# A change to a kernel

A Trainium2 kernel in raw Bass. Each change is traced through the code before it is run; then its result is given, and at the end why.

## The inputs

From the reference program:

~~~python
kernel_name = 'mk_adaln_d1_jaxref_r8_02c83b'
~~~

The reference program's inputs, by name, type and shape:

~~~text
L0_attn_x: float32 [2, 512, 512]
L0_attn_wq: float32 [512, 4096]
L0_attn_wk: float32 [512, 1024]
L0_attn_wv: float32 [512, 1024]
L0_attn_wo: float32 [4096, 512]
L0_ffn_w12: float32 [1024, 512]
L0_ffn_b12: float32 [1024]
L0_ffn_w3: float32 [512, 512]
L0_ffn_b3: float32 [512]
L0_c: float32 [2, 512]
L0_wmod: float32 [512, 3072]
~~~

## The kernel

This version passes the check below. Parts that the changes do not touch are left out, as marked.

~~~python
import concourse.bass as bass
from concourse import mybir
from contextlib import ExitStack
import numpy as np
B, T, HID = 2, 512, 512
H, KV, HD = 32, 8, 128
FF = 512
P = 128
TT = T // P
KC = HID // P
REP = H // KV
EPS = 1e-5
SCALE = 1.0 / float(np.sqrt(HD))
MASKED = -1.0e30
HIGHEST = 3.0e38
SLOTS = B * TT
ORDER = [0, 3, 1, 2]
QT = 4
W32 = P // QT
HALF = HD // 2
PLACES = [2, 4]
CHUNKS = {0: [(0, 1)], 1: [(0, 2)], 2: [(0, 2), (2, 3)], 3: [(0, 2), (2, 4)]}
CHUNKS_BEFORE = [sum(len(CHUNKS[ORDER[r]]) for r in range(s)) for s in range(TT + 1)]
CHUNKS_UNIT = CHUNKS_BEFORE[TT]
ROPE_FIRST = 6
ROPE_GROUP = 10
UNITS = [(u // B, u % B) for u in range(B * (KV - 2))] + [(KV - 2, 0), (KV - 1, 0), (KV - 1, 1), (KV - 2, 1)]
LOAD = [sum(UNITS[v][0] != UNITS[v - 1][0] for v in range(1, u + 1)) for u in range(len(UNITS))]
F_ROWS = 3 * KC
F_SLOTS = [TT * (u + 2) - 2 for u in range(F_ROWS)]
MOVES = 16 * QT
def adaln_block(nc, x, wq, wk, wv, wo, w12, b12, w3, b3, c, wmod, cos_t, sin_t, mask_t, ident_t, out):
    f32, f32r, i32 = mybir.dt.float32, mybir.dt.float32r, mybir.dt.int32
    ALU, ACT = mybir.AluOpType, mybir.ActivationFunctionType
    x_tiles = x.rearrange("b (i p) f -> p (b i) f", p=P)
    out_tiles = out.rearrange("b (i p) f -> p (b i) f", p=P)
    wq_v = wq.rearrange("(k p) n -> p k n", p=P)
    wk_v = wk.rearrange("(k p) n -> p k n", p=P)
    wv_v = wv.rearrange("(k p) n -> p k n", p=P)
    wo_v = wo.rearrange("(h p) n -> p h n", p=P)
    wmod_v = wmod.rearrange("(p k) n -> p k n", p=P)
    w12_v = w12.rearrange("(m p) k -> p m k", p=P)
    w3_v = w3.rearrange("(n p) m -> p n m", p=P)
    spread = nc.dram_tensor("spread_dram", (2, QT, W32, REP, T), f32).ap()
    v_dram = nc.dram_tensor("v_dram", (P, QT, P), f32).ap()
    f_dram = nc.dram_tensor("f_dram", (2, F_ROWS, HID, P), f32).ap()
    gates_dram = nc.dram_tensor("gates_dram", (2, B, HID), f32).ap()
    st = ExitStack()
    with st:
        def sb(name, shape, dt=f32):
            return st.enter_context(nc.sbuf_tensor(name, shape, dt))
        def over(name, shape, dt=f32):
            with nc.sbuf_tensor(name, shape, dt) as t:
                return t
        def sem(name):
            return st.enter_context(nc.semaphore(name))
        cos_sb = sb("cos_sb", [P, T])
        sin_sb = sb("sin_sb", [P, T])
        mask_sb = sb("mask_sb", [P, T])
        ident = sb("ident", [P, P])
        acc = sb("acc", [P, B * TT, HID])
        hT = [sb(f"hT_{s}", [P, KC, B * T], f32r) for s in ("hi", "lo")]
        x4_e1 = over("x4_e1", [P, KC, HID])
        wq_hi_sb = sb("wq_hi_sb", [P, KC, REP * HD], f32r)
        wq_raw = over("wq_raw", [P, KC, REP * HD])
        wq_s = [wq_hi_sb, sb("wq_lo_sb", [P, KC, REP * HD], f32r)]
        x_ring = over("x_ring", [P, TT, HID])
        wk_hi_sb = sb("wk_hi_sb", [P, KC, HD], f32r)
        wk_raw = over("wk_raw", [P, KC, HD])
        wk_s = [wk_hi_sb, sb("wk_lo_sb", [P, KC, HD], f32r)]
        wv_hi_sb = sb("wv_hi_sb", [P, KC, HD], f32r)
        wv_raw = over("wv_raw", [P, KC, HD])
        wv_s = [wv_hi_sb, sb("wv_lo_sb", [P, KC, HD], f32r)]
        wmod_sb = over("wmod_sb", [P, 6, KC, HID])
        wo_hi_sb = sb("wo_hi_sb", [P, REP, HID], f32r)
        wo_raw = over("wo_raw", [P, REP, HID])
        wo_s = [wo_hi_sb, sb("wo_lo_sb", [P, REP, HID], f32r)]
        y_tmp = over("y_tmp", [P, TT, HID])
        attn = [sb(f"attn_{s}", [P, 2, REP * P], f32r) for s in ("hi", "lo")]
        pT, pT_raw = [[None, None], [None, None]], [None, None]
        for par in range(2):
            shape = [P, REP, PLACES[par], P]
            pT[0][par] = sb(f"pT_hi{par}", shape, f32r)
            pT_raw[par] = over(f"pT_raw{par}", shape)
            pT[1][par] = sb(f"pT_lo{par}", shape, f32r)
        wmod_blocks = [wmod_sb[:, (3, 5, 4, 0, 1, 2)[m], :, :] for m in range(6)]
        gate_k = over("gate_k", [P, B, HID])
        kT = [[None, None], [None, None]]
        k_both = [sb(f"k_both{b}", [P, 2, T], f32r) for b in range(B)]
        for b in range(B):
            for s in range(2):
                kT[s][b] = k_both[b][:, s, :]
        v_s = [sb(f"v_{s}", [P, B, TT, HD], f32r) for s in ("hi", "lo")]
        qT = [[None, None], [None, None]]
        x4_e0, x4_y0 = None, None
        for half in range(2):
            for s in range(2):
                if half == 0:
                    home = over(f"x4_{('e0', 'y0')[s]}", [P, KC, HID])
                    x4_e0, x4_y0 = (home, None) if s == 0 else (x4_e0, home)
                qT[s][half] = sb(f"qT_{s}{half}", [P, T // W32, REP, W32], f32r)
        probs = [sb(f"probs{par}", [P, PLACES[par], QT, QT, W32]) for par in range(2)]
        turned = sb("turned", [P, QT, TT, P])
        rope_tmp = sb("rope_tmp", [P, 2, 2, T])
        f_raw = over("f_raw", [P, HID])
        f_hi_sb = sb("f_hi_sb", [P, HID], f32r)
        gate_a0 = over("gate_a0", [P, HID])
        f_blocks = over("f_blocks", [P, HID])
        f_lo_sb = sb("f_lo_sb", [P, HID], f32r)
        cT = sb("cT", [P, B, KC])
        c_exp = sb("c_exp", [P, B, KC])
        c_silu = sb("c_silu", [P, B, KC])
        mod = sb("mod", [P, 6 * KC, B])
        one_plus = sb("one_plus", [P, 2 * KC, B])
        b12T = sb("b12T", [P, 2 * FF // P])
        neg_b1 = sb("neg_b1", [P, FF // P])
        stats = sb("stats", [P, B * TT, 6])
        moments = sb("moments", [P, B * TT, 2])
        rstd = sb("rstd", [P, B * TT, 1])
        var_eps = sb("var_eps", [P, B * TT, 1])
        newton = sb("newton", [P, B * TT, 1])
        shift = sb("shift", [P, B * TT, 1])
        neg_max = sb("neg_max", [P, 2, QT])
        row_sum = sb("row_sum", [P, 2, QT])
        row_inv = sb("row_inv", [P, 2, QT])
        def bank(name):
            return st.enter_context(nc.psum_tensor(name, [P, 512], f32))
        s_banks = [bank(f"s_bank{i}") for i in range(QT)]
        q_bank, x_bank, o_bank, out_bank = bank("q_bank"), bank("x_bank"), bank("o_bank"), bank("out_bank")
        ident_in, tables_in, c_in, b_in = sem("ident_in"), sem("tables_in"), sem("c_in"), sem("b_in")
        mask_in, h_hi_act = sem("mask_in"), sem("h_hi_act")
        x_in, wmod_in = [sem(f"x_in{i}") for i in range(3)], [sem(f"wmod_in{m}") for m in range(6)]
        wmod_half_in = [sem(f"wmod_half_in{m}") for m in range(2)]
        wq_in = [sem(f"wq_in{h}") for h in range(REP)]
        wk_in, wv_in, wo_in = sem("wk_in"), sem("wv_in"), sem("wo_in")
        wq_hi, wq_lo, wk_hi, wk_lo = sem("wq_hi"), sem("wq_lo"), sem("wk_hi"), sem("wk_lo")
        wv_hi, wv_lo, wo_hi = sem("wv_hi"), sem("wv_lo"), sem("wo_hi")
        wo_lo, wo_lo_dve = sem("wo_lo"), sem("wo_lo_dve")
        dve_chain, zeros_made = sem("dve_chain"), sem("zeros_made")
        mod_rows, mod_rows_copied = sem("mod_rows"), sem("mod_rows_copied")
        c_exped, c_ready, mod_made, mod_read, mod_ready = (
            sem("c_exped"), sem("c_ready"), sem("mod_made"), sem("mod_read"), sem("mod_ready"))
        stats_made, moments_ready, norm_ready = sem("stats_made"), sem("moments_ready"), sem("norm_ready")
        x_normed, x_turned = [sem(f"x_normed{b}") for b in range(B)], sem("x_turned")
        h_ready, h_hi, h_lo = ([sem(f"h_{s}{b}") for b in range(B)] for s in ("ready", "hi", "lo"))
        k_proj, q_proj, roped, rope_sum, rope_hi, rope_lo = (
            sem("k_proj"), sem("q_proj"), sem("roped"), sem("rope_sum"), sem("rope_hi"), sem("rope_lo"))
        v_proj, v_turned, v_out, v_in, v_hi, v_lo = (
            sem("v_proj"), sem("v_turned"), sem("v_out"), sem("v_in"), sem("v_hi"), sem("v_lo"))
        scores_ready, rows_maxed, exp_done, inv_ready, probs_normed = (
            sem("scores_ready"), sem("rows_maxed"), sem("exp_done"), sem("inv_ready"), sem("probs_normed"))
        blocks_turned, blocks_out, pT_in = sem("blocks_turned"), sem("blocks_out"), [sem(f"pT_in{par}") for par in range(2)]
        pT_hi, pT_lo, scores_masked = sem("pT_hi"), sem("pT_lo"), sem("scores_masked")
        attn_done, attn_hi, attn_lo = sem("attn_done"), sem("attn_hi"), sem("attn_lo")
        wo_made, wo_added = sem("wo_made"), sem("wo_added")
        w12_in, w3_in = [sem(f"w12_in{i}") for i in range(KC)], sem("w3_in")
        f_in, f_turned, f_hi, f_lo, f_out = sem("f_in"), sem("f_turned"), sem("f_hi"), sem("f_lo"), sem("f_out")
        gates_made, gates_out, gate_in = sem("gates_made"), sem("gates_out"), [sem(f"gate_in{a}") for a in range(3)]
        xr_in = [sem(f"xr_in{i}") for i in range(TT)]
        x_gated, x_joined, out_gated, x1_normed, h2_turned, h2_ready, h2_hi, h2_lo = (
            sem("x_gated"), sem("x_joined"), sem("out_gated"), sem("x1_normed"), sem("h2_turned"), sem("h2_ready"),
            [sem(f"h2_hi{b}") for b in range(B)], [sem(f"h2_lo{b}") for b in range(B)])
        b3_in, gate_b3, x1_b3, up_made, e_exped, e_made, x4_made, x4_hi, x4_lo = (
            sem("b3_in"), sem("gate_b3"), sem("x1_b3"), sem("up_made"), sem("e_exped"), sem("e_made"), sem("x4_made"), sem("x4_hi"),
            sem("x4_lo"))
        down_made, down_gated, y_made, y_made_pool, y_stored = (
            sem("down_made"), sem("down_gated"), sem("y_made"), sem("y_made_pool"), sem("y_stored"))
        w12T = [hT[s][:, :, :].rearrange("p k t -> p (k t)") for s in range(2)]
        qT_flat = [[qT[s][half][:, :, :, :].rearrange("p (k t) h w -> p k (t h w)", k=KC) for half in range(2)] for s in range(2)]
        w3T = [qT_flat[s][1] for s in range(2)]
        h2T = [[wq_s[s][:, :, :], wo_s[s][:, :, :]] for s in range(2)]
        h2_tmp = [wq_raw, wo_raw]
        x4 = [[qT_flat[s][0], wq_s[s][:, :, :]] for s in range(2)]
        x4_e, x4_y = [x4_e0, x4_e1], [x4_y0, wq_raw]
        xn2 = rope_tmp[:, :, :, :].rearrange("p s c t -> p (s c) t")
        gate_w = [[gate_a0[:, :], sin_sb[:, :]], [gate_k[:, b, :] for b in range(B)]]
        b3_w = f_raw[:, :]
        v_blocks = turned[:, :, 0, :].rearrange("p c (i x) -> p i c x", x=W32)
        v_rows = turned[:, :, 0, :].rearrange("p a (i x) -> p i a x", x=W32)
        v_parts = [v_s[s][:, :, :, :].rearrange("p b i (a x) -> p b i a x", x=W32) for s in range(2)]
        gate_b3_w = [cos_sb[:, :], b3_w]
        p_flat = [probs[par][:, :, :, :, :].rearrange("p a c q s -> p (a c q s)") for par in range(2)]
        turned_flat = turned[:, :, :, :].rearrange("p c a t -> p (c a t)")
        zeros = p_flat[0][:, 0:T]
        MODS, TURNED = [0, 1, 3, 4, 5, 2], [0, 1, 3, 4]
        mod_banks = [q_bank, out_bank, out_bank, s_banks[3], q_bank, x_bank]
        mod_row = [rope_tmp[0:B, 0, 0, :], rope_tmp[0:B, 0, 1, :], f_raw[0:B, :], f_raw[0:B, :], f_blocks[0:B, :], f_blocks[0:B, :]]
        h_tmp = [[p_flat[1][:, k * T:(k + 1) * T] for k in range(KC)], [turned_flat[:, k * T:(k + 1) * T] for k in range(KC)]]
        ln2_banks = [[q_bank, x_bank, q_bank, x_bank], [q_bank, x_bank, out_bank, o_bank]]
        up_banks = [(q_bank, x_bank), (s_banks[0], s_banks[1]), (s_banks[2], s_banks[3]), (q_bank, x_bank)]
        up_banks += [(q_bank, x_bank), (out_bank, o_bank), (s_banks[2], s_banks[3]), (s_banks[0], s_banks[1])]
        down_banks = [[s_banks[2], s_banks[3], s_banks[0], s_banks[1]], [q_bank, x_bank, out_bank, o_bank]]
        rope_banks = [x_bank, q_bank, out_bank, q_bank, out_bank, out_bank]
        POOL_SUMS = (1, 2)
        PARTS = [(0, 0), (0, 1), (1, 0)]
        def need(eng, s, per, g, off):
            if isinstance(g, int):
                if per * g + off > 0:
                    eng.wait_ge(s, per * g + off)
            elif per + off > 0:
                eng.wait_ge(s, g * per + off)
            else:
                assert per * (KV - 2) + off <= 0
        def tile_of(s):
            return ORDER[s % TT]
        def width(s, t):
            return W32 * (QT * tile_of(s) + t + 1)
        def rope_q_at(s):
            return s + (s > 0) + (s > TT)
        def rope_k_at(s):
            return rope_q_at(s) + 1
        def chunks_to(s):
            return CHUNKS_UNIT * (s // TT) + CHUNKS_BEFORE[s % TT]
        def query_of(s):
            u = (s + 5) // 4
            return u // 2, u % 2, u % 2, (s + 5) % 4
        def rope_rows(n, dims):
            rows = rope_tmp[:, n % 2, 0, :]
            return rows if dims == 2 else rows.rearrange("p (t w) -> p t w", w=W32)
        def row_tile(n):
            return TT * (n // TT) + ORDER[n % TT]
        def x_row(n):
            return f_raw[:, :] if n < 2 else x_ring[:, (n + 2) % TT, :]
        def w12_block(s, k, u):
            return w12T[s][:, (KC * u + k) * P:(KC * u + k + 1) * P]
        def w3_columns(s, m):
            return w3T[s].rearrange("p n (m c) -> p n m c", c=P)[:, :, m, :]
        def fresh(v):
            return 0 < v < len(UNITS) and LOAD[v] != LOAD[v - 1]
        def makes_v(g, s):
            return s == TT - 1 if g == KV - 1 else s % TT == 2
        def batch_of(v):
            return UNITS[v][1]
        def f_row_at(g, s):
            m = SLOTS * g + s
            return F_SLOTS.index(m) if m in F_SLOTS else None
        def slot_rows(par, t, n):
            return probs[par][:, :, :, t, :].rearrange("p a c s -> p (a c) s")[:, n[0]:n[1], :]
        def prob_rows(s, t):
            i, par = tile_of(s), s % 2
            first = QT * (PLACES[par] - 1 - i)
            return slot_rows(par, t, (first, first + QT * i + t + 1))
        block = st.enter_context(nc.Block())
        @block.sync
        def _(sp):
            def load_wmod(m, part=slice(0, KC), done=None):
                sp.dma_start(wmod_blocks[m][:, part, :],
                             wmod_v[:, part, m * HID:(m + 1) * HID]).then_inc(done or wmod_in[m], 16)
            def load_wmod_halves(m):
                load_wmod(m, slice(0, KC // 2), wmod_half_in[m])
                load_wmod(m, slice(KC // 2, KC))
            def load_wq(g, h):
                at = g * (REP * HD) + h * HD
                sp.dma_start(wq_raw[:, :, h * HD:(h + 1) * HD], wq_v[:, :, at:at + HD]).then_inc(wq_in[h], 16)
            def load_wk(g):
                sp.dma_start(wk_raw[:, :, :], wk_v[:, :, g * HD:(g + 1) * HD]).then_inc(wk_in, 16)
            def load_wv(g):
                sp.dma_start(wv_raw[:, :, :], wv_v[:, :, g * HD:(g + 1) * HD]).then_inc(wv_in, 16)
            def load_wo(g):
                sp.dma_start(wo_raw[:, :, :], wo_v[:, g * REP:(g + 1) * REP, :]).then_inc(wo_in, 16)
            def blocks_to_dram(g, s):
                par, i = s % 2, tile_of(s)
                need(sp, blocks_turned, SLOTS, g, s + 1)
                need(sp, pT_in[par], 16 * TT, g, 16 * (s // 2))
                for h in range(REP):
                    sp.dma_start(spread[par, :, :, h, 0:(i + 1) * P].rearrange("c s n -> s c n"),
                                 turned[W32 * h:W32 * (h + 1), :, TT - 1 - i:, :].rearrange("p c a t -> p c (a t)")
                                 ).then_inc(blocks_out, 16)
            def blocks_to_keys(g, s):
                par, i = s % 2, tile_of(s)
                need(sp, blocks_out, MOVES * SLOTS, g, MOVES * (s + 1))
                need(sp, attn_done, SLOTS, g, s - 1)
                sp.dma_start(pT_raw[par][:, :, PLACES[par] - 1 - i:, :].rearrange("p h a t -> p h (a t)"),
                             spread[par, :, :, :, 0:(i + 1) * P].rearrange("c s h n -> (c s) h n")).then_inc(pT_in[par], 16)
            load_wmod_halves(0)
            for i in range(2):
                sp.dma_start(acc[:, 2 * i:2 * i + 2, :], x_tiles[:, 2 * i:2 * i + 2, :]).then_inc(x_in[i], 16)
            load_wmod_halves(1)
            load_wk(0)
            for h in range(2):
                load_wq(0, h)
            sp.dma_start(acc[:, TT:2 * TT, :], x_tiles[:, TT:2 * TT, :]).then_inc(x_in[2], 16)
            for h in range(2, REP):
                load_wq(0, h)
            for dst, src in ((cos_sb, cos_t), (sin_sb, sin_t)):
                sp.dma_start(dst[:, :], src).then_inc(tables_in, 16)
            load_wv(0)
            load_wmod(3)
            sp.dma_start(mask_sb[:, :], mask_t).then_inc(mask_in, 16)
            for m in (4, 5, 2):
                load_wmod(m)
            sp.dma_start(b12T[:, :], b12.rearrange("(m p) -> p m", p=P), allow_slow_non_contiguous=True).then_inc(b_in, 16)
            def load_f_rows(u):
                if u > 0:
                    sp.wait_ge(f_out, MOVES * 2 * u)
                else:
                    sp.wait_ge(gates_out, 16 * 2)
                src = w12_v[:, u, :] if u < 2 * KC else w3_v[:, u - 2 * KC, :]
                sp.dma_start(f_raw[:, :], src).then_inc(f_in, 16)
            def store_v(g, off):
                need(sp, v_turned, 2, g, off)
                need(sp, v_in, 2 * 16, g, 16 * (off - 1))
                for a in range(QT):
                    sp.dma_start(v_dram[:, a, :].rearrange("(c y) n -> y c n", y=W32),
                                 turned[W32 * a:W32 * (a + 1), :, 0, :]).then_inc(v_out, 16)
            def load_v(g, off):
                need(sp, v_out, 2 * MOVES, g, MOVES * off)
                sp.dma_start(turned[:, :, 0, :], v_dram).then_inc(v_in, 16)
            def store_f_rows(u):
                sp.wait_ge(f_lo, u + 1)
                for part, src in enumerate((f_hi_sb, f_lo_sb)):
                    for a in range(QT):
                        rows = slice(W32 * a, W32 * (a + 1))
                        sp.dma_start(f_dram[part, u, :, rows].rearrange("(c r) m -> r c m", r=W32),
                                     src[rows, :].rearrange("r (c m) -> r c m", m=W32).bitcast(f32)).then_inc(f_out, 16)
            def load_w12(m):
                for u in (m, KC + m):
                    for part in range(2):
                        sp.dma_start(w12T[part][:, KC * P * u:KC * P * (u + 1)].rearrange("p (k m) -> p k m", k=KC).bitcast(f32),
                                     f_dram[part, u, :, :].rearrange("(k p) m -> p k m", p=P)).then_inc(w12_in[m], 16)
            def load_gate(a, b):
                sp.dma_start(gate_w[a][b], gates_dram[a, b:b + 1, :].to_broadcast([P, HID])).then_inc(gate_in[a + b * (1 - a) * 2], 16)
            def load_row(n):
                sp.dma_start(x_row(n), x_tiles[:, row_tile(n), :]).then_inc(xr_in[n % TT], 16)
            def group(g, first=False, last=False):
                for s in range(SLOTS):
                    m, r = SLOTS * g + s, s % TT
                    v = m // TT + 2
                    if f_row_at(g, s + 1) is not None:
                        load_f_rows(f_row_at(g, s + 1))
                    if fresh(v):
                        sp.wait_ge(q_proj, REP * (v - 1) + r + 1)
                        load_wq(UNITS[v][0], r)
                        if r == 1:
                            sp.wait_ge(k_proj, v)
                            load_wk(UNITS[v][0])
                        if r == 3:
                            sp.wait_ge(v_proj, v)
                            load_wv(UNITS[v][0])
                    if r == 3 and fresh(m // TT):
                        sp.wait_ge(wo_made, m - 3)
                        load_wo(UNITS[m // TT][0])
                    if g == KV - 2 and s == 6:
                        sp.wait_ge(gates_out, 16 * 2)
                        sp.wait_ge(f_out, MOVES * 2 * F_ROWS)
                        load_gate(0, 0)
                        load_row(0)
                    if s == 0 and last:
                        sp.wait_ge(x_joined, 1)
                        load_row(1)
                    if s == 1 and last:
                        sp.wait_ge(k_proj, B * KV)
                        load_row(2)
                        load_row(3)
                    if s == 3 and last:
                        sp.wait_ge(roped, ROPE_GROUP * KV)
                        load_gate(0, 1)
                    if s == 5 and last:
                        sp.wait_ge(scores_ready, QT * (SLOTS * KV - TT))
                        for b in range(B):
                            load_gate(1, b)
                    if f_row_at(g, s - 2) is not None:
                        store_f_rows(f_row_at(g, s - 2))
                    if not (first and s == 0):
                        blocks_to_keys(g, s - 1)
                    if s == 1 and first:
                        sp.wait_ge(mod_rows, 4)
                        load_wo(0)
                    if s > 0 and makes_v(g, s - 1):
                        load_v(g, 2 + (s - 1) // TT)
                    if s == 4 and last:
                        sp.wait_ge(v_proj, B * KV)
                        load_row(TT)
                        load_row(TT + 1)
                    if s in (4, 5) and last:
                        load_w12(s - TT)
                    if s == 5 and last:
                        load_w12(2)
                    if s == 4 and last:
                        sp.wait_ge(x_joined, TT)
                        load_row(TT + 2)
                        load_row(TT + 3)
                        sp.dma_start(b3_w, b3.rearrange("(a n) -> a n", a=1).to_broadcast([P, HID])).then_inc(b3_in, 16)
                    blocks_to_dram(g, s)
                    if makes_v(g, s):
                        store_v(g, 2 + s // TT)
                    if first and s in (3, 4):
                        a = 4 - s
                        sp.wait_ge(gates_made, s - 2)
                        sp.dma_start(gates_dram[a, :, :], mod_row[(2, 5)[a]]).then_inc(gates_out, 16)
            store_v(0, 1)
            load_v(0, 1)
            group(0, first=True)
            for g in range(1, KV - 1):
                group(g)
            group(KV - 1, last=True)
            blocks_to_keys(KV - 1, SLOTS - 1)
            load_w12(3)
            sp.wait_ge(scores_ready, QT * SLOTS * KV)
            for part in range(2):
                for n in range(KC):
                    sp.dma_start(w3T[part][:, n, :].rearrange("p (m c) -> p m c", m=KC).bitcast(f32),
                                 f_dram[part, 2 * KC + n, :, :].rearrange("(m p) c -> p m c", p=P)).then_inc(w3_in, 16)
            for w in range(B * TT):
                if w < TT or w - TT in POOL_SUMS:
                    sp.wait_ge(y_made_pool, w + 1 if w < TT else TT + POOL_SUMS.index(w - TT) + 1)
                else:
                    sp.wait_ge(y_made, w - TT + 1 - sum(TT + i < w for i in POOL_SUMS))
                sp.dma_start(out_tiles[:, w, :], acc[:, w, :]).then_inc(y_stored, 16)
            sp.wait_ge(y_stored, 16 * B * TT)
        @block.tensor
        def _(pe):
            def product(dst, lhs, rhs, chunks, ready=None):
                todo = [(cc, a, b) for cc in chunks for a, b in PARTS]
                for k, (cc, a, b) in enumerate(todo):
                    if ready is not None and k % len(PARTS) == 0:
                        pe.wait_ge(ready, cc + 1)
                    last = pe.matmul(dst, lhs(a, cc), rhs(b, cc), start=(k == 0), stop=(k == len(todo) - 1))
                return last
            def project_k(b, ready=None):
                product(x_bank[:, :], lambda a, k: wk_s[a][:, k, :],
                        lambda a, k: hT[a][:, k, b * T:(b + 1) * T], range(KC), ready).then_inc(k_proj, 1)
            def first_k():
                for k in range(KC + 1):
                    if k < KC:
                        pe.wait_ge(*((h_hi[0], k + 1) if k < 2 else (h_hi_act, k - 1)))
                        for a in range(2):
                            pe.matmul(x_bank[:, :], wk_s[a][:, k, :], hT[0][:, k, 0:T], start=(k == 0 and a == 0), stop=False)
                    if k >= 1:
                        pe.wait_ge(h_lo[0], k)
                        last = pe.matmul(x_bank[:, :], wk_s[0][:, k - 1, :], hT[1][:, k - 1, 0:T], start=False, stop=(k == KC))
                last.then_inc(k_proj, 1)
            def project_v(b):
                product(x_bank[:, :], lambda a, k: wv_s[a][:, k, :],
                        lambda a, k: hT[a][:, k, b * T:(b + 1) * T], range(KC)).then_inc(v_proj, 1)
            def project_q(dst, b, h, ready=None):
                product(dst, lambda a, k: wq_s[a][:, k, h * HD:(h + 1) * HD],
                        lambda a, k: hT[a][:, k, b * T:(b + 1) * T], range(KC), ready).then_inc(q_proj, 1)
            def slot_query(g, s):
                v, h = (SLOTS * g + s + 5) // TT, (s + 5) % TT
                if not (isinstance(g, int) and g == 0 and s == 0):
                    need(pe, roped, ROPE_GROUP, g, ROPE_FIRST + rope_q_at(s) - (1 if s % TT == 1 else 0))
                pe.wait_ge(wq_lo, REP * LOAD[v] + h + 1)
                project_q(q_bank[:, :], batch_of(v), h)
            def scores(g, s):
                b, i = s // TT, tile_of(s)
                if s % TT == 0:
                    need(pe, rope_lo, ROPE_GROUP, g, (ROPE_FIRST - 1) if s == 0 else ROPE_FIRST + rope_q_at(2) + 1)
                for t in range(QT):
                    need(pe, rows_maxed, QT * SLOTS, g, QT * (s - 1) + t + 1)
                    n = width(s, t)
                    if i == 0:
                        pe.matmul(s_banks[t][:, 0:2 * P].rearrange("p (a n) -> p a n", a=2)[:, :, 0:n], qT[0][b][:, t, :, :],
                                  k_both[b][:, :, 0:n], start=True, stop=False)
                        pe.matmul(s_banks[t][:, 0:n], qT[1][b][:, t, :, :], kT[0][b][:, 0:n],
                                  start=False, stop=True).then_inc(scores_ready, 1)
                    else:
                        product(s_banks[t][:, 0:n], lambda a, _: qT[a][b][:, QT * i + t, :, :],
                                lambda a, _: kT[a][b][:, 0:n], [0]).then_inc(scores_ready, 1)
            def attend(g, s):
                b, i, par = s % SLOTS // TT, tile_of(s), s % 2
                need(pe, attn_lo, SLOTS, g, s)
                if s % TT == 0:
                    need(pe, v_lo, 2, g, (s + SLOTS) // TT - 1)
                for n, (lo, hi) in enumerate(CHUNKS[i]):
                    done = chunks_to(s + SLOTS) - 2 * CHUNKS_UNIT + n + 1
                    for bb, ready in enumerate((pT_hi, pT_lo)):
                        need(pe, ready, 2 * CHUNKS_UNIT, g, done)
                        for st_ in range(lo, hi):
                            for a in range(2 - bb):
                                last = pe.matmul(o_bank[:, :], v_s[a][:, b, st_, :], pT[bb][par][:, :, PLACES[par] - 1 - i + st_, :],
                                                 start=(st_ == 0 and a == 0 and bb == 0), stop=(st_ == i and bb == 1))
                last.then_inc(attn_done, 1)
            def project_out(g, s, dst=None, added=None):
                need(pe, attn_lo, SLOTS, g, s + 1)
                dst = dst or out_bank
                if isinstance(g, int) and g == 0 and s == 0:
                    pe.wait_ge(gates_made, 2)
                need(pe, wo_added, SLOTS, g, s if added is None else added)
                todo = [(h, a, bb) for h in range(REP) for a, bb in PARTS]
                if s % TT == 0:
                    todo.sort(key=lambda p: p[2])
                for n, (h, a, bb) in enumerate(todo):
                    if s % TT == 0:
                        load = LOAD[(SLOTS * g + s) // TT]
                        if (a, bb) == (0, 0):
                            pe.wait_ge(wo_hi, REP * load + h + 1)
                        if bb == 1:
                            pe.wait_ge(*((wo_lo, wo_lo_dve)[h // 2], 2 * load + h % 2 + 1))
                    last = pe.matmul(dst[:, :], attn[a][:, s % 2, h * P:(h + 1) * P], wo_s[bb][:, h, :],
                                     start=(n == 0), stop=(n == len(todo) - 1))
                last.then_inc(wo_made, 1)
            def group(g, first=False, last=False):
                for s in range(TT if last else SLOTS):
                    r = s % TT
                    scores(g, s)
                    if first and s == 0:
                        turn_rows(3)
                        turn_rows(4)
                        pe.wait_ge(roped, 5)
                        project_q(out_bank[:, :], 1, 0, h_lo[1])
                    if first and s == 2:
                        modulation_rows(2)
                    if not (last and s == 3):
                        slot_query(g, s)
                    if first and s == 1:
                        pe.wait_ge(roped, ROPE_FIRST + rope_k_at(0) + 1)
                        modulation_rows(5)
                    if s == 3 and not first and not last:
                        project_out(g, s - 4)
                    v = (SLOTS * g + s) // TT + 1
                    if r == 0:
                        need(pe, wk_lo, 1, 0, 1 + LOAD[v])
                        need(pe, v_turned, 2, g, 1 + s // TT)
                        project_k(batch_of(v))
                    if makes_v(g, s):
                        if first and s == 2:
                            pe.wait_ge(gates_made, 1)
                        need(pe, wv_lo, 1, 0, 1 + LOAD[v])
                        need(pe, roped, ROPE_GROUP, g, ROPE_FIRST + rope_k_at(s - r) + 1)
                        project_v(batch_of(v))
                    if first and s == 3:
                        pe.wait_ge(mod_read, 1)
                    if not (first and s < 3):
                        attend(g, s - 3)
                    if (s != 3 or last) and not (first and s < 4):
                        project_out(g, s - 4)
            def last_unit():
# ... lines 529 to 567 left out
            def warm(count):
                for _ in range(count):
                    pe.matmul(x_bank[:, :], zeros[:, 0:P], zeros, start=True, stop=True)
            pe.wait_ge(zeros_made, 1)
            warm(3)
            pe.wait_ge(c_ready, 1)
            def modulation_rows(m, part=None):
                for k in range(KC):
                    if part in (None, k * 2 // KC):
                        if k == 0 and part == 0:
                            pe.wait_ge(wmod_half_in[m], 16)
                        elif part is None or k == KC // 2:
                            pe.wait_ge(wmod_in[m], 16)
                        last = pe.matmul(mod_banks[m][0:B, :], c_silu[:, :, k], wmod_blocks[m][:, k, :],
                                         start=(k == 0), stop=(k == KC - 1))
                if part != 0:
                    last.then_inc(mod_rows, 1)
            def turn_rows(m):
                pe.wait_ge(mod_rows_copied, TURNED.index(m) + 1)
                for n in range(KC):
                    at = 2 * (KC * m + n)
                    last = pe.transpose(o_bank[:, at:at + 2], mod_row[m][:, n * P:(n + 1) * P], ident[0:B, 0:B])
                last.then_inc(mod_made, 1)
# ... lines 591 to 682 left out
        def _(dve):
            chain = [0]
            def link(ins):
                chain[0] += 1
                ins.then_inc(dve_chain, 1)
                dve.wait_ge(dve_chain, chain[0])
            def rotate(src, ring):
                a, b = rope_tmp[:, ring, 0, :], rope_tmp[:, ring, 1, :]
                nc.vector.tensor_tensor(a, src[:, :], cos_sb[:, :], ALU.mult)
                nc.vector.tensor_tensor(b[0:HALF, :], src[HALF:HD, :], sin_sb[HALF:HD, :], ALU.mult)
                nc.vector.tensor_tensor(b[HALF:HD, :], src[0:HALF, :], sin_sb[0:HALF, :], ALU.mult).then_inc(roped, 1)
            def rotate_q(g, s):
                n = ROPE_FIRST + rope_q_at(s)
                need(dve, q_proj, SLOTS, g, s + 6)
                need(dve, rope_lo, ROPE_GROUP, g, n - 1)
                rotate(q_bank, n % 2)
            def rotate_k(g, s):
                n = ROPE_FIRST + rope_k_at(s)
                need(dve, k_proj, 2, g, 2 + s // TT)
                need(dve, rope_lo, ROPE_GROUP, g, n - 1)
                rotate(x_bank, n % 2)
# ... lines 704 to 724 left out
            def invert(g, s):
                par = s % 2
                need(dve, exp_done, QT * SLOTS, g, QT * (s + 1))
                need(dve, probs_normed, SLOTS, g, s - 1)
                nc.vector.reciprocal(row_inv[:, par, :], row_sum[:, par, :]).then_inc(inv_ready, 1)
# ... lines 730 to 738 left out
            def attn_low(g, s):
                need(dve, attn_hi, SLOTS, g, s + 1)
                nc.vector.tensor_tensor(attn[1][:, s % 2, :], o_bank[:, :], attn[0][:, s % 2, :].bitcast(f32),
                                        ALU.subtract).then_inc(attn_lo, 1)
            def turn_v(g, off):
                need(dve, v_proj, 2, g, off)
                nc.vector.transpose(v_blocks, x_bank[:, :].rearrange("p (i c x) -> p i c x", c=QT, x=W32)).then_inc(v_turned, 1)
            def v_low(g, b, off):
                need(dve, v_hi, 2, g, off)
                nc.vector.tensor_tensor(v_parts[1][:, b, :, :, :], v_rows, v_parts[0][:, b, :, :, :].bitcast(f32),
                                        ALU.subtract).then_inc(v_lo, 1)
            def wo_low(n, h):
                dve.wait_ge(wo_hi, REP * n + h + 1)
                nc.vector.tensor_tensor(wo_s[1][:, h, :], wo_raw[:, h, :], wo_s[0][:, h, :].bitcast(f32),
                                        ALU.subtract).then_inc(wo_lo_dve, 1)
            def add_out(g, s, first=False, src=None):
                w = TT * batch_of((SLOTS * g + s) // TT) + tile_of(s)
                src = src or out_bank
# ... lines 757 to 761 left out
            def group(g, first=False, last=False):
                for s in range(TT if last else SLOTS):
# ... lines 764 to 770 left out
                    if last and s in (1, 2):
                        add_x1(s - 1)
                    elif not (last and s == 3) and not (first and s < 5):
                        add_out(g, s - 5, first=first or (g == 1 and s < 5))
                    if last and s == 3:
# ... lines 776 to 789 left out
                    v = (SLOTS * g + s) // TT
                    if first and s == 3 or r == 0 and not first and (v == 1 or fresh(v - 1)):
                        for n in range(2, REP):
                            wo_low(LOAD[max(v, 1) - 1], n)
                    if not (first and s == 0):
                        turn_blocks(g, s)
                    if r == 0:
                        rotate_k(g, s)
                    if makes_v(g, s):
                        turn_v(g, 2 + s // TT)
                    if not (first and s < 3) and not (last and s == 3):
                        attn_low(g, s - 3)
                    if r == 0:
                        v_low(g, s // TT, 1 + s // TT)
                    if f_row_at(g, s) is not None:
                        turn_f(f_row_at(g, s))
            def last_unit():
                g = KV - 1
# ... lines 808 to 855 left out
            def norm_x1(b):
                dve.wait_ge(norm_ready, B + b + 1)
                dve.wait_ge(rope_lo, ROPE_GROUP * KV)
                for w in range(TT * b, TT * (b + 1)):
                    nc.vector.tensor_scalar(xn2[:, w % TT, :], acc[:, w, :], moments[:, w, 0:1], rstd[:, w, :],
                                            ALU.subtract, ALU.mult).then_inc(x1_normed, 1)
            def moments_of(b, done):
                dve.wait_ge(stats_made, TT * done)
                for w in range(TT * b, TT * (b + 1)):
                    last = nc.vector.bn_aggr(moments[:, w, :], stats[:, w, :])
                last.then_inc(moments_ready, 1)
                dve.wait_ge(moments_ready, done)
            def norm_scale(b, done):
                moments_of(b, done)
                w = slice(TT * b, TT * (b + 1))
                v, y, t = var_eps[:, w, :], rstd[:, w, :], newton[:, w, :]
                link(nc.vector.tensor_scalar(v, moments[:, w, 1:2], EPS, None, ALU.add))
                link(nc.vector.tensor_scalar(y.bitcast(i32), v.bitcast(i32), -0.5, float(0x5f3759df), ALU.mult, ALU.add))
                for _ in range(3):
# ... lines 875 to 877 left out
                nc.vector.scalar_tensor_tensor(out=shift[:, w, :], in0=moments[:, w, 0:1], scalar=-1.0, in1=y,
                                               op0=ALU.mult, op1=ALU.mult).then_inc(norm_ready, 1)
            def add_x1(n, src=None):
                s = SLOTS * KV - (3 * TT if n < TT else B * TT) + n
                src = src or out_bank
# ... lines 883 to 888 left out
            def turn_f(u):
                dve.wait_ge(f_in, 16 * (u + 1))
                if u > 0:
                    dve.wait_ge(f_out, MOVES * 2 * u)
                nc.vector.transpose(f_blocks[:, :], f_raw[:, :]).then_inc(f_turned, 1)
            def x1_stats(n):
                w = row_tile(n)
                dve.wait_ge(wo_added, SLOTS * KV - (3 * TT if n < TT else B * TT) + n + 1)
                nc.vector.bn_stats(stats[:, w, :], acc[:, w, :]).then_inc(stats_made, 1)
            def low_part(parts, at, src, hi, count, done):
                dve.wait_ge(hi, count)
                nc.vector.tensor_tensor(parts[1][at], src, parts[0][at].bitcast(f32), ALU.subtract).then_inc(done, 1)
            def h_low(k):
                low_part(hT, (slice(None), k, slice(T, 2 * T)), h_tmp[1][k], h_hi[1], k + 1, h_lo[1])
            nc.vector.memset(zeros, 0.0).then_inc(zeros_made, 1)
            dve.wait_ge(c_exped, 1)
            link(nc.vector.tensor_scalar(c_exp[:, :, :], c_exp[:, :, :], 1.0, None, ALU.add))
            link(nc.vector.reciprocal(c_silu[:, :, :], c_exp[:, :, :]))
            nc.vector.tensor_tensor(c_silu[:, :, :], c_silu[:, :, :], cT[:, :, :], ALU.mult).then_inc(c_ready, 1)
# ... lines 908 to 921 left out
            def first_rotation(n):
                dve.wait_ge(*((q_proj, n) if n else (k_proj, 1)))
                if n >= 2:
                    dve.wait_ge(rope_lo, n - 1)
                rotate(rope_banks[n], n % 2)
# ... lines 927 to 941 left out
            def read_modulation():
                dve.wait_ge(mod_made, 4)
                link(nc.vector.tensor_copy(mod[:, 3 * KC:5 * KC, :].rearrange("p m b -> p (m b)"), o_bank[:, 6 * KC:10 * KC]))
                nc.vector.tensor_scalar(one_plus[:, KC:2 * KC, :], mod[:, 4 * KC:5 * KC, :], 1.0, None, ALU.add).then_inc(mod_read, 1)
            def gate_rows(m):
                dve.wait_ge(mod_rows, MODS.index(m) + 1)
# ... lines 948 to 957 left out
            def h2_low(b, k):
                dve.wait_ge(h2_hi[b], k + 1)
                nc.vector.tensor_tensor(h2T[1][b][:, k, :], h2_tmp[b][:, k, :], h2T[0][b][:, k, :].bitcast(f32),
                                        ALU.subtract).then_inc(h2_lo[b], 1)
# ... lines 962 to 972 left out
            def finish(b):
                if b == 1:
                    dve.wait_ge(y_made_pool, TT)
                for i in range(TT + 1):
                    if i < TT:
                        dve.wait_ge(down_made, TT * b + i + 1)
                        nc.vector.tensor_tensor(y_tmp[:, i, :], down_banks[b][i][:, :], gate_w[1][b], ALU.mult).then_inc(down_gated, 1)
                    if i >= 1 and b == 1 and i - 1 not in POOL_SUMS:
                        w = TT * b + i - 1
                        dve.wait_ge(down_gated, w + 1)
# ... lines 983 to 989 left out
        def _(act):
            def split_hi(dst, src, done):
                nc.scalar.activation(dst, src, ACT.Copy).then_inc(done, 1)
            def wq_high(n, h):
                act.wait_ge(wq_in[h], 16 * (n + 1))
                split_hi(wq_s[0][:, :, h * HD:(h + 1) * HD], wq_raw[:, :, h * HD:(h + 1) * HD], wq_hi)
            def wk_high(n):
                act.wait_ge(wk_in, 16 * (n + 1))
                split_hi(wk_s[0][:, :, :], wk_raw[:, :, :], wk_hi)
            def wv_high(n):
                act.wait_ge(wv_in, 16 * (n + 1))
                split_hi(wv_s[0][:, :, :], wv_raw[:, :, :], wv_hi)
            def wo_high(n, h):
                act.wait_ge(wo_in, 16 * (n + 1))
                split_hi(wo_s[0][:, h, :], wo_raw[:, h, :], wo_hi)
            def exponents(g, s):
                par = s % 2
                for t in range(QT):
                    need(act, rows_maxed, QT * SLOTS, g, QT * s + t + 1)
                    rows = prob_rows(s, t)
                    nc.scalar.activation(rows, rows, ACT.Exp, bias=neg_max[:, par, t:t + 1], scale=-1.0,
                                         accum_out=row_sum[:, par, t:t + 1]).then_inc(exp_done, 1)
            def normalise(g, s):
                par = s % 2
                need(act, inv_ready, SLOTS, g, s + 1)
                for t in range(QT):
                    rows = prob_rows(s, t)
                    last = nc.scalar.activation(rows, rows, ACT.Copy, scale=row_inv[:, par, t:t + 1])
                last.then_inc(probs_normed, 1)
            def probs_high(g, s):
                par, i = s % 2, tile_of(s)
                need(act, pT_in[par], 16 * TT, g, 16 * (s // 2 + 1))
                need(act, attn_done, SLOTS, g, s - 1)
                place = PLACES[par] - 1 - i
                for lo, hi in CHUNKS[i]:
                    split_hi(pT[0][par][:, :, place + lo:place + hi, :], pT_raw[par][:, :, place + lo:place + hi, :], pT_hi)
            def rotated_high(g, n, dst):
                need(act, rope_sum, ROPE_GROUP, g, n + 1)
                split_hi(dst, rope_rows(n, len(dst.shape)), rope_hi)
            def q_high(g, s):
                _, ring, _, h = query_of(s)
                if s % TT == 3:
                    need(act, scores_ready, QT * SLOTS, g, QT * (s + 1))
                rotated_high(g, ROPE_FIRST + rope_q_at(s), qT[0][ring][:, :, h, :])
            def k_high(g, s):
                rotated_high(g, ROPE_FIRST + rope_k_at(s), kT[0][(s // TT + 1) % B][:, :])
            def v_high(g, b, off):
                need(act, v_in, 2 * 16, g, 16 * off)
                split_hi(v_parts[0][:, b, :, :, :], v_rows, v_hi)
            def attn_high(g, s):
                need(act, attn_done, SLOTS, g, s + 1)
                need(act, wo_made, SLOTS, g, s - 1)
                split_hi(attn[0][:, s % 2, :], o_bank[:, :], attn_hi)
            def modulate_x(b, k):
                act.wait_ge(x_turned, KC * b + k + 1)
                nc.scalar.activation(h_tmp[b][k], s_banks[k][:, :], ACT.Identity, bias=mod[:, k, b:b + 1],
                                     scale=one_plus[:, k, b:b + 1]).then_inc(h_ready[b], 1)
                if b == 1:
                    act.wait_ge(h_ready[1], k + 1)
                    split_hi(hT[0][:, k, T:2 * T], h_tmp[1][k], h_hi[1])
            def f_high(u):
                act.wait_ge(f_turned, u + 1)
                split_hi(f_hi_sb[:, :], f_blocks[:, :], f_hi)
            def norm_x1(b):
                act.wait_ge(norm_ready, B + b + 1)
                act.wait_ge(h2_turned, KC)
                for w in range(TT * b, TT * (b + 1)):
                    nc.scalar.activation(xn2[:, w % TT, :], acc[:, w, :], ACT.Identity, bias=shift[:, w, :],
                                         scale=rstd[:, w, :]).then_inc(x1_normed, 1)
            def group(g, first=False, last=False):
                for s in range(TT if last else SLOTS):
# ... lines 1061 to 1065 left out
                    if first and s == 0:
                        normalise(g, s)
                    if not (last and s == 3):
                        q_high(g, s - 1)
                    if r == 1:
                        k_high(g, s - 1)
                    v = (SLOTS * g + s) // TT
                    if first and s == 3:
                        act.wait_ge(mod_rows, 6)
                    if first and s == 3 or r == 0 and not first and (v == 1 or fresh(v - 1)):
                        for n in range(REP):
                            wo_high(LOAD[max(v, 1) - 1], n)
                    if last and s == 3:
                        probs_high(g, s - 2)
                    if not (first and s == 0):
                        normalise(g, s)
                    if not (first and s < 2) and not (last and s == 3):
                        probs_high(g, s - 2)
                    if not (first and s < 3) and not (last and s == 3):
                        attn_high(g, s - 3)
                    if r == 0:
                        v_high(g, s // TT, 1 + s // TT)
                    if f_row_at(g, s - 1) is not None:
                        f_high(f_row_at(g, s - 1))
                    w = (SLOTS * g + s + SLOTS - 1) // TT
                    if fresh(w):
# ... lines 1092 to 1138 left out
            def copy_rows(m):
                act.wait_ge(mod_rows, MODS.index(m) + 1)
                split_hi(mod_row[m], mod_banks[m][0:B, :], mod_rows_copied)
# ... lines 1142 to 1189 left out
            def up_exp(u):
                act.wait_ge(up_made, 2 * u + 1)
                nc.scalar.activation(x4_e[u // TT][:, u % TT, :], up_banks[u][0][:, :], ACT.Exp,
                                     bias=neg_b1[:, u % TT:u % TT + 1], scale=-1.0).then_inc(e_exped, 1)
                act.wait_ge(e_exped, u + 1)
                nc.scalar.activation(x4_e[u // TT][:, u % TT, :], x4_e[u // TT][:, u % TT, :], ACT.Copy, bias=1.0).then_inc(e_made, 1)
            def x4_high(u):
                act.wait_ge(x4_made, u + 1)
                split_hi(x4[0][u // TT][:, u % TT, :], x4_y[u // TT][:, u % TT, :], x4_hi)
# ... lines 1199 to 1209 left out
        def _(pool):
            def split_lo(dst, src, hi, done):
                nc.gpsimd.tensor_tensor(dst, src, hi.bitcast(f32), ALU.subtract).then_inc(done, 1)
            def wq_low(n, h):
                pool.wait_ge(wq_hi, REP * n + h + 1)
                cols = slice(h * HD, (h + 1) * HD)
                split_lo(wq_s[1][:, :, cols], wq_raw[:, :, cols], wq_s[0][:, :, cols], wq_lo)
            def wk_low(n):
                pool.wait_ge(wk_hi, n + 1)
                split_lo(wk_s[1][:, :, :], wk_raw[:, :, :], wk_s[0][:, :, :], wk_lo)
            def wv_low(n):
                pool.wait_ge(wv_hi, n + 1)
                split_lo(wv_s[1][:, :, :], wv_raw[:, :, :], wv_s[0][:, :, :], wv_lo)
            def wo_low(n, h):
                pool.wait_ge(wo_hi, REP * n + h + 1)
                split_lo(wo_s[1][:, h, :], wo_raw[:, h, :], wo_s[0][:, h, :], wo_lo)
            def f_low(u):
                pool.wait_ge(f_hi, u + 1)
                split_lo(f_lo_sb[:, :], f_blocks[:, :], f_hi_sb[:, :], f_lo)
            def rotated_sum(g, n):
                a, b = rope_tmp[:, n % 2, 0, :], rope_tmp[:, n % 2, 1, :]
                need(pool, roped, ROPE_GROUP, g, n + 1)
                nc.gpsimd.tensor_tensor(a, a, b, ALU.add).then_inc(rope_sum, 1)
            def rotated_low(g, n, hi, lo):
                need(pool, rope_hi, ROPE_GROUP, g, n + 1)
                split_lo(lo, rope_rows(n, len(lo.shape)), hi, rope_lo)
            def q_low(g, s):
                _, ring, _, h = query_of(s)
                rotated_low(g, ROPE_FIRST + rope_q_at(s), qT[0][ring][:, :, h, :], qT[1][ring][:, :, h, :])
            def k_low(g, s):
                b = (s // TT + 1) % B
                rotated_low(g, ROPE_FIRST + rope_k_at(s), kT[0][b][:, :], kT[1][b][:, :])
            def probs_low(g, s):
                par, i = s % 2, tile_of(s)
                place = PLACES[par] - 1 - i
                for n, (lo, hi) in enumerate(CHUNKS[i]):
                    need(pool, pT_hi, 2 * CHUNKS_UNIT, g, chunks_to(s + SLOTS) - 2 * CHUNKS_UNIT + n + 1)
                    at = slice(place + lo, place + hi)
                    split_lo(pT[1][par][:, :, at, :], pT_raw[par][:, :, at, :], pT[0][par][:, :, at, :], pT_lo)
            def group(g, first=False, last=False):
                for s in range(TT if last else SLOTS):
# ... lines 1251 to 1260 left out
                    v = (SLOTS * g + s) // TT
                    if first and s == 3 or r == 0 and not first and (v == 1 or fresh(v - 1)):
                        for n in range(2):
                            wo_low(LOAD[max(v, 1) - 1], n)
                    if not (first and s < 2):
                        probs_low(g, s - 2)
                    if not (last and s == 3):
                        rotated_sum(g, ROPE_FIRST + rope_q_at(s))
                    if r == 0:
                        rotated_sum(g, ROPE_FIRST + rope_k_at(s))
                    if f_row_at(g, s - 1) is not None:
                        f_low(f_row_at(g, s - 1))
                    w = (SLOTS * g + s + SLOTS - 1) // TT
                    if fresh(w):
# ... lines 1275 to 1301 left out
            def join_y(b, i):
                w = TT * b + i
                pool.wait_ge(down_gated, w + 1)
                pool.wait_ge(x1_b3, w + 1)
                nc.gpsimd.tensor_tensor(acc[:, w, :], acc[:, w, :], y_tmp[:, i, :], ALU.add).then_inc(y_made_pool, 1)
# ... lines 1307 to 1314 left out
            def q_first(n):
                rotated_low(0, n, qT[0][0][:, :, n - 1, :], qT[1][0][:, :, n - 1, :])
# ... lines 1317 to 1333 left out
            def x4_low(u):
                pool.wait_ge(x4_hi, u + 1)
                at = (u // TT, u % TT)
                split_lo(x4[1][at[0]][:, at[1], :], x4_y[at[0]][:, at[1], :], x4[0][at[0]][:, at[1], :], x4_lo)
# ... lines 1338 to 1345 left out
            def add_bias(w):
                pool.wait_ge(x1_normed, w + 1)
                pool.wait_ge(gate_b3, w // TT + 1)
                nc.gpsimd.tensor_tensor(acc[:, w, :], acc[:, w, :], gate_b3_w[w // TT], ALU.add).then_inc(x1_b3, 1)
# ... lines 1350 to 1366 left out
def rope_tables():
# ... lines 1368 to 1373 left out
    scaled = np.where(mid, (1 - smooth) * inv / factor + smooth * inv, scaled).astype(np.float32)
    freqs = np.arange(T, dtype=np.float32)[:, None] * scaled[None, :]
    cos, sin = np.cos(freqs).T, np.sin(freqs).T
    return (np.ascontiguousarray(np.concatenate([cos, cos])).astype(np.float32),
            np.ascontiguousarray(np.concatenate([sin, -sin])).astype(np.float32))
def causal_mask():
    mask = np.zeros((P, T), np.float32)
    mask[:, T - W32:] = np.tile(np.triu(np.full((W32, W32), MASKED, np.float32), 1), (REP, 1))
    return mask
_INS = ['L0_attn_x', 'L0_attn_wq', 'L0_attn_wk', 'L0_attn_wv', 'L0_attn_wo', 'L0_ffn_w12', 'L0_ffn_b12',
        'L0_ffn_w3', 'L0_ffn_b3', 'L0_c', 'L0_wmod']
def kernel(**inputs):
# ... lines 1386 to 1393 left out
    for name, a in given:
        arrays[f"in_{name}_dram"] = a
        args.append(nc.dram_tensor(f"in_{name}_dram", a.shape, mybir.dt.from_np(a.dtype), kind="ExternalInput").ap())
    args.append(nc.dram_tensor("out_dram", (B, T, HID), mybir.dt.float32, kind="ExternalOutput").ap())
# ... lines 1398 to 1401 left out
~~~

## The check

Each version is built for the chip and then run in the instruction-level simulator with its race detector on. The run must end, and the outputs must be finite and agree with the reference within bounds. A version can fail by a data race, a semaphore race, a deadlock, NaN or inf, wrong values, a read of memory that it has not written, or a refusal by the build. The simulator fills memory that was never written with NaN and refuses most reads of bytes that still belong to an earlier tile.

## Change 1, to the kernel above

~~~diff
--- before.py
+++ after.py
@@ -27,7 +27,7 @@
 UNITS = [(u // B, u % B) for u in range(B * (KV - 2))] + [(KV - 2, 0), (KV - 1, 0), (KV - 1, 1), (KV - 2, 1)]
 LOAD = [sum(UNITS[v][0] != UNITS[v - 1][0] for v in range(1, u + 1)) for u in range(len(UNITS))]
 F_ROWS = 3 * KC
-F_SLOTS = [TT * (u + 2) - 2 for u in range(F_ROWS)]
+F_SLOTS = [TT * (u + 2) - 3 for u in range(F_ROWS)]
 MOVES = 16 * QT
 def adaln_block(nc, x, wq, wk, wv, wo, w12, b12, w3, b3, c, wmod, cos_t, sin_t, mask_t, ident_t, out):
     f32, f32r, i32 = mybir.dt.float32, mybir.dt.float32r, mybir.dt.int32
~~~

### Trace

1. The diff has one hunk. `F_SLOTS` goes from `TT * (u + 2) - 2` to `TT * (u + 2) - 3`, with TT = 4 and F_ROWS = 12. The list 6, 10, 14, ..., 50 becomes 5, 9, 13, ..., 49. Its reader is `f_row_at`, which places `load_f_rows` (at s+1), `turn_f` (at s), `f_high` and `f_low` (at s-1) and `store_f_rows` (at s-2). Buffers: `f_raw`, `f_blocks`, `f_hi_sb`, `f_lo_sb`, `f_dram`. Semaphores: `f_in`, `f_turned`, `f_hi`, `f_lo`, `f_out`, and `gates_out` as a gate.

2. New positions by global slot m = 8g + s. Row 0 is loaded at m = 4, turned at 5, split at 6, stored at 7. Row 1 is loaded at 8, turned at 9, split at 10, stored at 11. Middle row 5 is loaded at 24, turned at 25, stored at 27. Last row 11 is loaded at 48 (g = 6, s = 0), turned at 49, split at 50, stored at 51. Row 0 was loaded at m = 5 before.

3. What does the first load require? `load_f_rows(0)` takes the else branch: `sp.wait_ge(gates_out, 16 * 2)`. That protects `f_raw[0:B]` and `f_blocks[0:B]`, which hold `mod_row[2]` and `mod_row[5]` until they have gone to `gates_dram`. Two DMA completions of 16 each are needed.

4. Who increments `gates_out`? The printed sync block does it in one place: `if first and s in (3, 4)`, with `a = 4 - s`, `sp.wait_ge(gates_made, s - 2)`, and a DMA with `.then_inc(gates_out, 16)`. The statement stands at the end of the loop body, after `blocks_to_dram(g, s)` and `makes_v`. So s = 3 issues a = 1 (total 16), and s = 4 issues a = 0 (total 32). The sync block is printed whole; the omitted `gate_rows` on the Vector queue is tied by name to `gates_made`, and both gate stores are issued by this queue.

5. Does the load now come before the second store? Group 0 by hand on the sync queue:
   - s = 3: `f_row_at(0, 4)` looks for 4 in [5, 9, ...] and gives None. The body runs `blocks_to_keys(0, 2)`, then `load_v(0, 2)` since `makes_v(0, 2)` is true, then `blocks_to_dram(0, 3)`, then the gate store a = 1. `gates_out` can reach 16.
   - s = 4: the first statement of interest is `if f_row_at(g, s + 1) is not None`. It looks for 5, finds index 0, and calls `load_f_rows(0)`. The queue waits for `gates_out` >= 32.
   - The DMA that would bring 16 to 32 is at the bottom of this same iteration, behind the wait.

   A wait holds the issuing sequencer, and no later statement of this queue can be issued past it. The Trainium skill's DMA page says that any semaphore wait for a DMA happens on the issuing sequencer before dispatch. The value stays at 16.

6. Before the change the same call sat at the top of s = 5, when both stores had been issued, so the wait was satisfiable. Could another engine's progress release the queue now? None holds a `gates_out` increment in the printed code, and the missing increment depends only on this queue moving on. The cycle is the queue waiting on itself, and it does not depend on timing.

7. Effect on the others: `blocks_to_keys(0, 3)` is never issued, so `pT_in[1]` stops at 16. ACT then halts in `probs_high(0, 3)`, which needs `pT_in[1]` >= 32. Pool, PE and Vector follow. Nothing of the output is written.

8. Remaining places. Row to row, load u waits for `f_out` >= 256·u (MOVES * 2 = 128, so 128·u): two parts by QT moves of 16 give 2·4·16 = 128 per row, which agrees. The store of row 0 at m = 7 precedes the load of row 1 at m = 8 on the queue, so that order holds. `store_f_rows` waits for `f_lo` >= u + 1, made in slot u's s-1 position on Pool, ahead of it. The figure 256 above is wrong; 128·u stands.

9. The end side: row 11 is stored at m = 51 (g = 6, s = 3), before `load_gate(0, 0)` at g = 6, s = 6 waits for `f_out` of all 12 rows. That stays satisfiable. The shift does harm only at row 0.

10. Weighing: the only fault found is the self-wait on `gates_out` at slot 4 of group 0. It is met on every schedule, and before any possible race on `f_raw`, because the load that could race is the one held back. The forecast is that the run stalls with the sync queue at `gates_out` >= 32, a deadlock.

Verdict before the run: it deadlocks (chance of passing: 2 in 100).

### Result

The version deadlocked.

~~~text
DeadlockException: Deadlock detected!
simulate(): machine quiescent with 17 timeline(s) still parked — deadlock:
  core 0 I-134: parked on SemWait { wait: SyncWait { sync_type: semaphore, id: 194, ant_name: Some("gates_out"), wait_mode: sem_ge_imm, wait_value: Some(32), wait_reg: None }, receive_overhead_ns: 0 }
  core 0 I-1631: parked on SemWait { wait: SyncWait { sync_type: semaphore, id: 180, ant_name: Some("attn_lo"), wait_mode: sem_ge_imm, wait_value: Some(3), wait_reg: None }, receive_overhead_ns: 12 }
  core 0 I-5985: parked on SemWait { wait: SyncWait { sync_type: semaphore, id: 172, ant_name: Some("blocks_out"), wait_mode: sem_ge_imm, wait_value: Some(320), wait_reg: None }, receive_overhead_ns: 11 }
  core 0 I-8207: parked on SemWait { wait: SyncWait { sync_type: semaphore, id: 174, ant_name: Some("pT_in1"), wait_mode: sem_ge_imm, wait_value: Some(32), wait_reg: None }, receive_overhead_ns: 4 }
  core 0 I-9888: parked on SemWait { wait: SyncWait { sync_type: semaphore, id: 175, ant_name: Some("pT_hi"), wait_mode: sem_ge_imm, wait_value: Some(5), wait_reg: None }, receive_overhead_ns: 35 }
[cut]
~~~

## Trying a fix

Step 5 found it: I-134 is the sync queue in `load_f_rows(0)`, parked on `gates_out` >= 32 ahead of its own second gate store. Both stores must be issued before slot 4; delaying row 0 alone would make row 1's load at m = 8 precede `store_f_rows(0)`.

~~~diff
--- before.py
+++ after.py
@@ -385,8 +385,8 @@
                     if makes_v(g, s):
                         store_v(g, 2 + s // TT)
-                    if first and s in (3, 4):
-                        a = 4 - s
-                        sp.wait_ge(gates_made, s - 2)
-                        sp.dma_start(gates_dram[a, :, :], mod_row[(2, 5)[a]]).then_inc(gates_out, 16)
+                    if first and s == 3:
+                        for a in (1, 0):
+                            sp.wait_ge(gates_made, 2 - a)
+                            sp.dma_start(gates_dram[a, :, :], mod_row[(2, 5)[a]]).then_inc(gates_out, 16)
             store_v(0, 1)
             load_v(0, 1)
~~~

Both gate stores now precede `load_f_rows(0)`, so `gates_out` reaches 32 and `f_raw` is overwritten only after they finish. The new risk is the wait for `gates_made` >= 2 ahead of `blocks_to_keys(0, 3)`. The call of `gate_rows` is left out, but its matmuls belong to slot 2 and the printed waits of slot 4 on Vector need no sync work beyond slot 3. The other rows keep their load, turn, split, store order. Chance of passing: 86 in 100.

The patched version passed the check.

The pass confirms that row 0 can load at m = 4, and that `gates_made` reaches 2 without slot 4's sync work, which the forecast partly guessed since the `gate_rows` call is left out. The patch cures the fault and keeps the whole change. Unlike in the original kernel, `blocks_to_keys(0, 3)` is now issued after the wait for `gates_made` >= 2; a load of row 0 at the top of slot 4 brings this with it, since that load needs both gate stores. "Both stores must be issued before slot 4" is too strict: slot 4's top, before the load, would do. The patched version was not run on a chip.

## Why change 1 failed

The deciding rule comes from the code, one in-order queue waiting for its own later DMA, and from the Trainium skill's DMA page: the wait is held on the issuing sequencer. A chip would hang too. In the original kernel the same lines were safe because row 0's load came at the top of slot 5, after the bottom of slot 4.

The trace in hindsight. The forecast was right, and by the real cause. Step 5 decided it, by running slots 3 and 4 on the sync queue. Step 8 first says "load u waits for `f_out` >= 256·u"; the value is MOVES * 2 = 128 per row, which the step itself corrects. Step 7's stop of `pT_in[1]` at 16 fits the parked wait for 32; its line on the Vector engine leans on partly left-out code, and the parked wait for `blocks_out` at 320 is likely there. Step 4's link to `gate_rows` rests on a left-out body. Step 5's list for slot 3 is incomplete: since `fresh(2)` holds, the queue also issues `load_wq` and `load_wv` there, after waits for `q_proj` and `v_proj`; this does not touch the cause. The trace names no second fault, and the patched version, with the rows still at 5, 9, ..., 49, met none.

To carry over. When a change moves a wait earlier on a queue, check, for each place it moves to, that no increment it counts is issued later on that same queue or depends on a later statement of it, down to the order of statements within one loop pass. Increments from other engines are fine if they need nothing from behind the wait. The first entry of a slot table deserves its own look, since its wait may differ from that of the others.
